# A change to a kernel

A Trainium2 kernel in Tile for eight cores. Each change is traced through the code before it is run; then its result is given, and at the end why.

## The inputs

From the reference program:

~~~python
kernel_name = 'mk_flamingo_gated_d1_seqx_r4_14b053'
~~~

The reference program's inputs, by name, type and shape, before any split over the cores:

~~~text
x: bfloat16 [32, 100, 256]
ctx_1024: bfloat16 [32, 361, 256]
g_xattn: bfloat16 [1]
g_ffn: bfloat16 [1]
L0_xattn_Wq: bfloat16 [256, 256]
L0_xattn_bq: bfloat16 [256]
L0_xattn_Wk: bfloat16 [256, 256]
L0_xattn_bk: bfloat16 [256]
L0_xattn_Wv: bfloat16 [256, 256]
L0_xattn_bv: bfloat16 [256]
L0_xattn_Wo: bfloat16 [256, 256]
L0_xattn_bo: bfloat16 [256]
L0_ffn_gate_weight: bfloat16 [8, 256]
L0_ffn_gate_bias: bfloat16 [8]
L0_ffn_up_weights: bfloat16 [8, 128, 256]
L0_ffn_down_weights: bfloat16 [8, 256, 128]
L0_ffn_shared_up_weight: bfloat16 [512, 256]
L0_ffn_shared_down_weight: bfloat16 [256, 512]
~~~

## The kernel

This version passes the check below.

~~~python
import numpy as np
import ml_dtypes
import concourse.tile as tile
from concourse import bass, mybir
BF = mybir.dt.bfloat16
F32 = mybir.dt.float32
ACT = mybir.ActivationFunctionType
ALU = mybir.AluOpType
AX = mybir.AxisListType
EIGHT = ("core_a", "core_b", "hbm")
GROUPS = [list(range(8))]
NB, SQ, SK, D, H = 4, 100, 361, 256, 16
KT = ((0, 121), (121, 120), (241, 120))
TT = ((0, 96), (96, 96), (192, 96), (288, 112))
def input_shard_spec():
    return {
        "x": (EIGHT, None, None),
        "ctx_1024": (EIGHT, None, None),
        "L0_ffn_up_weights": (EIGHT, None, None),
        "L0_ffn_down_weights": (EIGHT, None, None),
        "L0_ffn_shared_up_weight": (("core_a", "core_b"), "hbm"),
        "L0_ffn_shared_down_weight": ("hbm", ("core_a", "core_b")),
    }
def kernel(tc, ins, outs):
    nc = tc.nc
    out = outs[0].rearrange("b s d -> (b s) d").rearrange("(r t) d -> r t d", r=8)
    x = ins["x"].rearrange("b s d -> (b s) d")
    ctx = ins["ctx_1024"].rearrange("b s d -> (b s) d")
    ident_np = np.eye(128, dtype=np.float32).astype(ml_dtypes.bfloat16)
    p32 = np.arange(128) % 32
    mask_np = np.stack([(p32 < 16) * 0.25, (p32 >= 16) * 0.25], 1).astype(np.float32)
    ident_d = nc.inline_tensor(ident_np, name="ident_c")
    mask_d = nc.inline_tensor(mask_np, name="mask_c")
    with (
        tc.sbuf_pool(name="const", bufs=1) as cp,
        tc.sbuf_pool(name="work", bufs=2) as wp,
        tc.sbuf_pool(name="pp", bufs=3) as ppool,
        tc.psum_pool(name="scp", bufs=4) as scp,
        tc.psum_pool(name="avp", bufs=1) as avp,
        tc.psum_pool(name="gpp", bufs=3) as gpp,
    ):
        def gp(shape, dt=F32):
            return gpp.tile(shape, dt, name="gp", tag="gp")
        xall = cp.tile([128, 4, D], BF, name="xall")
        xq = cp.tile([100, 4, D], BF, name="xq")
        cg = [cp.tile([128, 3, D], BF, name=f"ctx{g}") for g in range(4)]
        wk, wq, wv, wo = (cp.tile([128, 2, D], BF, name=n) for n in ("wk", "wq", "wv", "wo"))
        ident = cp.tile([128, 128], BF, name="ident")
        mask = cp.tile([128, 2], F32, name="mask")
        bqk = cp.tile([128, 4], BF, name="bqk")
        gts = cp.tile([128, 2], BF, name="gts")
        gbias = cp.tile([128, 8], BF, name="gbias")
        wup = cp.tile([128, D], BF, name="wup")
        wdn = cp.tile([128, 2, 128], BF, name="wdn")
        wsu = cp.tile([128, 128], BF, name="wsu")
        wsd = cp.tile([128, 128], BF, name="wsd")
        gw = cp.tile([8, D], BF, name="gw")
        bvp = cp.tile([128, 2], BF, name="bvp")
        bor = cp.tile([1, D], BF, name="bor")
        def ctx_load(eng, g):
            if g < 3:
                eng.dma_start(out=cg[g][:], in_=ctx[g * 384:(g + 1) * 384, :].rearrange("(t p) d -> p t d", p=128))
            else:
                eng.dma_start(out=cg[3][:, 0:2, :], in_=ctx[1152:1408, :].rearrange("(t p) d -> p t d", p=128))
                eng.dma_start(out=cg[3][0:36, 2, :], in_=ctx[1408:1444, :])
        def w_load(eng, t, name):
            eng.dma_start(out=t[:], in_=ins[name].rearrange("(k p) d -> p k d", p=128))
        nc.sync.dma_start(out=xq[:, 0, :], in_=x[0:100, :])
        ctx_load(nc.scalar, 0)
        nc.scalar.preload_act_table_set("natural_log_exp_and_others")
        nc.sync.dma_start(out=ident[:], in_=ident_d[:, :])
        w_load(nc.sync, wk, "L0_xattn_Wk")
        w_load(nc.sync, wq, "L0_xattn_Wq")
        nc.gpsimd.dma_start(out=mask[:], in_=mask_d[:, :])
        nc.sync.dma_start(out=bqk[:, 2:4], in_=ins["L0_xattn_bk"].rearrange("(k p) -> p k", p=128))
        nc.sync.dma_start(out=bqk[:, 0:2], in_=ins["L0_xattn_bq"].rearrange("(k p) -> p k", p=128))
        w_load(nc.sync, wv, "L0_xattn_Wv")
        ctx_load(nc.sync, 1)
        nc.sync.dma_start(out=xq[:, 1:4, :], in_=x[100:400, :].rearrange("(t p) d -> p t d", p=100))
        nc.sync.dma_start(out=wup[:], in_=ins["L0_ffn_up_weights"].rearrange("e i h -> (e i) h"))
        nc.sync.dma_start(out=wdn[:], in_=ins["L0_ffn_down_weights"].rearrange("e (k p) i -> p (e k) i", p=128))
        nc.sync.dma_start(out=wsu[:], in_=ins["L0_ffn_shared_up_weight"][:, :])
        nc.sync.dma_start(out=wsd[:], in_=ins["L0_ffn_shared_down_weight"][:, :])
        ctx_load(nc.sync, 2)
        ctx_load(nc.sync, 3)
        for u in range(2):
            for c in range(2):
                r0 = c * 128 + u * 64
                nc.sync.dma_start(out=wo[c * 64:c * 64 + 64, u, :], in_=ins["L0_xattn_Wo"][r0:r0 + 64, :])
                nc.gpsimd.dma_start(out=bvp[c * 64:c * 64 + 64, u:u + 1], in_=ins["L0_xattn_bv"][r0:r0 + 64][:, None])
        nc.sync.dma_start(out=xall[:96, 0:3, :], in_=x[0:288, :].rearrange("(t p) d -> p t d", p=96))
        nc.sync.dma_start(out=xall[:112, 3, :], in_=x[288:400, :])
        nc.gpsimd.dma_start(out=bor[:], in_=ins["L0_xattn_bo"][None, :])
        nc.gpsimd.dma_start(out=gts[:, 0:1], in_=ins["g_xattn"][None, :].to_broadcast([128, 1]))
        nc.gpsimd.dma_start(out=gts[:, 1:2], in_=ins["g_ffn"][None, :].to_broadcast([128, 1]))
        nc.gpsimd.dma_start(out=gbias[:], in_=ins["L0_ffn_gate_bias"][None, :].to_broadcast([128, 8]))
        nc.gpsimd.dma_start(out=gw[:], in_=ins["L0_ffn_gate_weight"][:, :])
        ones = cp.tile([128, 2, 32], BF, name="ones")
        nc.vector.memset(ones[:], 0.0)
        nc.vector.memset(ones[:, 0, 0:16], 1.0)
        nc.vector.memset(ones[:, 1, 16:32], 1.0)
        onerow = cp.tile([1, 128], BF, name="onerow")
        nc.vector.memset(onerow[:], 1.0)
        vz = cp.tile([128, 12, 8, 64], BF, name="vz")
        vzu = vz[:].rearrange("p a h e -> p (a h e)").bitcast(mybir.dt.uint32)
        for j in range(4):
            nc.gpsimd.memset(vzu[:, j * 768:(j + 1) * 768], 0)
        epst = cp.tile([128, 1], F32, name="epst")
        nc.vector.memset(epst[:], 1e-5)
        sent = cp.tile([128, 4, 32], F32, name="sent")
        nc.gpsimd.memset(sent[:], 3.0e38)
        sfp = cp.tile([128, 4, 2, 8], F32, name="sfp")
        nc.gpsimd.memset(sfp[:], -3.0e38)
        def layernorm(src, n, dst):
            st = wp.tile([128, 6], F32, name="st", bufs=4)
            mv = wp.tile([128, 2], F32, name="mv", bufs=4)
            rs = wp.tile([128, 1], F32, name="rs", bufs=4)
            nc.vector.bn_stats(out=st[:n], in_=src)
            nc.vector.bn_aggr(out=mv[:n], in_=st[:n])
            nc.scalar.activation(rs[:n], mv[:n, 1:2], ACT.Ln, bias=epst[:n])
            nc.scalar.activation(rs[:n], rs[:n], ACT.Exp, scale=-0.5)
            nc.vector.tensor_scalar(out=dst, in0=src, scalar1=mv[:n, 0:1], scalar2=rs[:n], op0=ALU.subtract, op1=ALU.mult)
        tg = cp.tile([128, 2], F32, name="tg")
        xnT = cp.tile([128, 2, 400], BF, name="xnT")
        xns = [cp.tile([128, D], BF, name=f"xn{i}") for i in range(4)]
        qb = cp.tile([128, 2, 2, 400], BF, name="qb")
        def ln1_t(i):
            ps = gp([128, 2, 128], BF)
            for k in range(2):
                nc.tensor.transpose(ps[:, k, 0:100], xns[i][:100, k * 128:(k + 1) * 128], ident[:100, :100])
            nc.vector.tensor_copy(xnT[:, :, i * 100:i * 100 + 100], ps[:, :, 0:100])
        def qproj(lo, hi):
            for c in range(2):
                ps = gp([128, hi - lo])
                for k in range(2):
                    nc.tensor.matmul(ps[:], wq[:, k, c * 128:(c + 1) * 128], xnT[:, k, lo:hi], start=k == 0, stop=k == 1)
                nc.vector.scalar_tensor_tensor(
                    out=qb[:, c, :, lo:hi], in0=ps[:].unsqueeze(1).to_broadcast([128, 2, hi - lo]), scalar=bqk[:, c:c + 1],
                    in1=mask[:].unsqueeze(2).to_broadcast([128, 2, hi - lo]), op0=ALU.add, op1=ALU.mult)
        ctxT = cp.tile([128, 2, 1444], BF, name="ctxT")
        def ctx_group0():
            for k in range(2):
                ps = gp([128, 384], BF)
                for t in range(3):
                    nc.tensor.transpose(ps[:, t * 128:(t + 1) * 128], cg[0][:, t, k * 128:(k + 1) * 128], ident[:])
                if k == 0:
                    nc.vector.tensor_copy(ctxT[:, k, 0:384], ps[:])
                else:
                    nc.scalar.copy(ctxT[:, k, 0:384], ps[:])
        def ctx_group(g):
            w = 384 if g < 3 else 292
            ps = gp([128, 2, 384], BF)
            for t in range(3):
                n = min(128, w - t * 128)
                for k in range(2):
                    nc.tensor.transpose(ps[:, k, t * 128:t * 128 + n], cg[g][:n, t, k * 128:(k + 1) * 128], ident[:n, :n])
            nc.vector.tensor_copy(ctxT[:, :, g * 384:g * 384 + w], ps[:, :, 0:w])
        kT = cp.tile([128, 2, 1444], BF, name="kT")
        def kproj(b, c):
            if True:
                ps = gp([128, SK])
                for k in range(2):
                    nc.tensor.matmul(ps[:], wk[:, k, c * 128:(c + 1) * 128], ctxT[:, k, b * SK:(b + 1) * SK], start=k == 0, stop=k == 1)
                if c == 0 or b == 0:
                    nc.scalar.activation(kT[:, c, b * SK:(b + 1) * SK], ps[:], ACT.Identity, bias=bqk[:, 2 + c:3 + c])
                else:
                    nc.vector.tensor_scalar(out=kT[:, c, b * SK:(b + 1) * SK], in0=ps[:], scalar1=bqk[:, 2 + c:3 + c], scalar2=None, op0=ALU.add)
        def vproj(b, js):
            if True:
                ps = gp([128, len(js), D])
                for jj, j in enumerate(js):
                    k0, kn = KT[j]
                    for k in range(2):
                        nc.tensor.matmul(ps[:kn, jj, :], ctxT[:, k, b * SK + k0:b * SK + k0 + kn], wv[:, k, :], start=k == 0, stop=k == 1)
                kn = KT[js[0]][1]
                src = ps[:kn].rearrange("p j (h a d) -> p (j h) a d", h=8, a=2)
                dst = vz[:kn, b * 3 + js[0]:b * 3 + js[0] + len(js)].rearrange("p j h e -> p (j h) e")
                base = dst[:, :, 0:16]
                dst4 = bass.AP(tensor=base.tensor, offset=base.offset, ap=[base.ap[0], base.ap[1], [48, 2], base.ap[2]])
                nc.vector.tensor_copy(dst4, src)
        attnT = cp.tile([128, 2, 400], BF, name="attnT")
        live = {}
        def scores(m):
            b, j = m // 3, m % 3
            k0, kn = KT[j]
            scs = [scp.tile([128, 512], F32, name="sc") for _ in range(4)]
            p = ppool.tile([128, 4, 400], BF, name="p")
            for c in range(2):
                for i in range(4):
                    r = 32 * i
                    nc.tensor.matmul(
                        scs[i][:kn, c * 200:(c + 1) * 200],
                        kT[r:r + 32, c, b * SK + k0:b * SK + k0 + kn],
                        qb[r:r + 32, c, :, b * SQ:(b + 1) * SQ],
                        start=True, stop=True)
            for i in range(4):
                nc.scalar.activation(p[:kn, i], scs[i][:kn, 0:400], ACT.Exp)
            live[m] = p
        def avstep(m):
            b, j = m // 3, m % 3
            kn = KT[j][1]
            p = live.pop(m)
            if j == 0:
                live["av"] = avp.tile([128, 512], F32, name="av")
            av = live["av"]
            for u in range(2):
                for z in range(2):
                    for ab in range(2):
                        for c in range(2):
                            for i in range(2):
                                q = 32 * (2 * c + i)
                                o = av[q:q + 32, z * 256 + u * 100:z * 256 + u * 100 + 100]
                                w = vz[:kn, b * 3 + j, c * 4 + 2 * u + i, ab * 32:ab * 32 + 32] if z == 0 else ones[:kn, ab, :]
                                nc.tensor.matmul(o, w, p[:kn, 2 * u + i, c * 200 + ab * 100:c * 200 + ab * 100 + 100],
                                                 start=(j == 0 and u == 0 and z == 0 and ab == 0),
                                                 stop=(j == 2 and ab == 1), skip_group_check=True)
            if j == 2:
                lz = wp.tile([128, 200], F32, name="lz")
                rz = wp.tile([128, 200], F32, name="rz")
                nc.scalar.activation(lz[:], av[:, 256:456], ACT.Ln)
                nc.scalar.activation(rz[:], lz[:], ACT.Exp, scale=-1.0)
                nc.vector.tensor_tensor(out=attnT[:, :, b * SQ:(b + 1) * SQ], in0=av[:, 0:200].rearrange("p (u q) -> p u q", u=2),
                                        in1=rz[:].rearrange("p (u q) -> p u q", u=2), op=ALU.mult)
        fmine = cp.tile([128, 768], BF, name="fmine")
        fall = cp.tile([128, 8, 768], BF, name="fall")
        gT = cp.tile([128, 2, 8], BF, name="gT")
        bias = cp.tile([128, D], F32, name="bias")
        xb = cp.tile([128, 4, D], F32, name="xb")
        def ffn_weights():
            ps = gp([128, 768], BF)
            for k in range(2):
                nc.tensor.transpose(ps[:, k * 128:(k + 1) * 128], wup[:, k * 128:(k + 1) * 128], ident[:])
                nc.tensor.transpose(ps[:, 384 + k * 128:384 + (k + 1) * 128], wdn[:, k, :], ident[:])
            nc.tensor.transpose(ps[:, 256:384], wsu[:], ident[:])
            nc.tensor.transpose(ps[:, 640:768], wsd[:], ident[:])
            nc.vector.tensor_copy(fmine[:], ps[:])
            with tc.collective(replica_groups=GROUPS, shared_outs=[fall[:]], sems=1) as cc:
                inc = cc.remote_dma_broadcast_einops(fall[:], fmine[:], remote_sem=cc.sems[0], repeat="R p f -> S p R f")
                cc.wait_inc(cc.sems[0], 16, acquire=[fall[:]])
        def ffn_consts():
            ps = gp([128, 2, 8], BF)
            for k in range(2):
                nc.tensor.transpose(ps[:, k, :], gw[:, k * 128:(k + 1) * 128], ident[:8, :8])
            nc.vector.tensor_copy(gT[:], ps[:])
            bvb = cp.tile([128, 2, 128], BF, name="bvb")
            nc.vector.tensor_copy(bvb[:], bvp[:].unsqueeze(2).to_broadcast([128, 2, 128]))
            ps = gp([128, D])
            for u in range(2):
                nc.tensor.matmul(ps[:], bvb[:, u, :], wo[:, u, :], start=u == 0, stop=False)
            nc.tensor.matmul(ps[:], onerow[:], bor[:], start=False, stop=True)
            nc.vector.tensor_scalar(out=bias[:], in0=ps[:], scalar1=tg[:, 0:1], scalar2=None, op0=ALU.mult)
            for i, (t0, n) in enumerate(TT):
                nc.gpsimd.tensor_tensor(out=xb[:n, i, :], in0=xall[:n, i, :], in1=bias[:n], op=ALU.add)
        mine = cp.tile([128, 4, D], BF, name="mine")
        def ffn(i):
            t0, n = TT[i]
            ps = gp([128, D])
            for u in range(2):
                nc.tensor.matmul(ps[:n], attnT[:, u, t0:t0 + n], wo[:, u, :], start=u == 0, stop=u == 1)
            x1 = wp.tile([128, D], F32, name="x1", bufs=4)
            nc.vector.scalar_tensor_tensor(out=x1[:n], in0=ps[:n], scalar=tg[:n, 0:1], in1=xb[:n, i, :], op0=ALU.mult, op1=ALU.add)
            xn = wp.tile([128, D], BF, name="xn2")
            layernorm(x1[:n], n, xn[:n])
            yield
            ps = gp([128, 2, 128], BF)
            for k in range(2):
                nc.tensor.transpose(ps[:, k, 0:n], xn[:n, k * 128:(k + 1) * 128], ident[:n, :n])
            xT = wp.tile([128, 2, 128], BF, name="xT")
            nc.vector.tensor_copy(xT[:, :, 0:n], ps[:, :, 0:n])
            yield
            lg = gp([128, 8])
            for k in range(2):
                nc.tensor.matmul(lg[:n], xT[:, k, 0:n], gT[:, k, :], start=k == 0, stop=k == 1)
            sc = wp.tile([128, 8], F32, name="rsc")
            nc.scalar.activation(sc[:n], lg[:n], ACT.Exp, scale=-1.0)
            nc.vector.tensor_scalar(out=sc[:n], in0=sc[:n], scalar1=1.0, scalar2=None, op0=ALU.add)
            nc.vector.reciprocal(sc[:n], sc[:n])
            sf = sfp[:, i]
            nc.vector.tensor_tensor(out=sf[:n, :, 0:4], in0=sc[:n].rearrange("p (g e) -> p g e", g=2), in1=gbias[:n].rearrange("p (g e) -> p g e", g=2), op=ALU.add)
            t8 = wp.tile([128, 2, 8], F32, name="t8")
            for g in range(2):
                nc.vector.max(out=t8[:n, g, :], in_=sf[:n, g, :])
            gs = wp.tile([128, 2], F32, name="gs")
            nc.vector.tensor_tensor(out=gs[:n], in0=t8[:n, :, 0], in1=t8[:n, :, 1], op=ALU.add)
            mk = wp.tile([128, 8], F32, name="mk")
            for g in range(2):
                nc.vector.scalar_tensor_tensor(out=mk[:n, g * 4:g * 4 + 4], in0=gs[:n, 0:1].to_broadcast([n, 4]), scalar=gs[:n, 1:2],
                                               in1=sf[:n, g, 0:4], op0=ALU.is_ge if g == 0 else ALU.is_lt, op1=ALU.mult)
            m8 = sent[:, i]
            nc.vector.max(out=m8[:n, 0:8], in_=mk[:n])
            rp = wp.tile([128, 8], F32, name="rp")
            nc.vector.match_replace(out=rp[:n], in_to_replace=m8[:n].rearrange("p (a b) -> p a b", b=8)[:, :, 0:2], in_values=mk[:n], imm_value=-3.0e38)
            w8 = wp.tile([128, 8], F32, name="w8")
            ws = wp.tile([128, 1], F32, name="ws")
            nc.vector.scalar_tensor_tensor(out=w8[:n], in0=rp[:n], scalar=-3.0e38, in1=sc[:n], op0=ALU.is_equal, op1=ALU.mult, accum_out=ws[:n])
            nc.vector.tensor_scalar(out=ws[:n], in0=ws[:n], scalar1=1e-20, scalar2=0.4, op0=ALU.add, op1=ALU.mult)
            nc.vector.reciprocal(ws[:n], ws[:n])
            cw = wp.tile([128, 8], BF, name="cw")
            nc.vector.tensor_scalar(out=cw[:n], in0=w8[:n], scalar1=ws[:n], scalar2=None, op0=ALU.mult)
            rs = []
            for g in range(3):
                ps = gp([128, 4, 128])
                for e in range(4):
                    for k in range(2):
                        lw = fall[:, g * 4 + e, k * 128:(k + 1) * 128] if g < 2 else fall[:, 2 * e + k, 256:384]
                        nc.tensor.matmul(ps[:, e, 0:n], lw, xT[:, k, 0:n], start=k == 0, stop=k == 1)
                r = wp.tile([128, 4, 128], BF, name="r", bufs=6)
                nc.scalar.activation(r[:, :, 0:n], ps[:, :, 0:n], ACT.Relu)
                rr = wp.tile([128, 4, 128], BF, name="rr", bufs=6)
                eng = nc.vector if i == 3 else nc.gpsimd
                eng.tensor_tensor(out=rr[:, :, 0:n], in0=r[:, :, 0:n], in1=r[:, :, 0:n], op=ALU.mult)
                rs.append(rr)
                yield
            r2 = []
            for g in range(2):
                pc = gp([128, 4, 128])
                for e in range(4):
                    nc.tensor.matmul(pc[:, e, 0:n], cw[:n, g * 4 + e:g * 4 + e + 1].to_broadcast([n, 128]), ident[:n, :n], start=True, stop=True)
                t = wp.tile([128, 4, 128], BF, name="r2", bufs=4)
                nc.vector.tensor_tensor(out=t[:, :, 0:n], in0=rs[g][:, :, 0:n], in1=pc[:, :, 0:n], op=ALU.mult)
                r2.append(t)
            r2.append(rs[2])
            yield
            ps = gp([128, D])
            for gi, g in enumerate((2, 0, 1)):
                if gi == 1:
                    yield
                for e in range(4):
                    rw_ = fall[:, g * 4 + e, 384:640] if g < 2 else fall[:, 2 * e:2 * e + 2, 640:768]
                    nc.tensor.matmul(ps[:n], r2[g][:, e, 0:n], rw_, start=(gi == 0 and e == 0), stop=(gi == 2 and e == 3))
            nc.vector.scalar_tensor_tensor(out=mine[:n, i, :], in0=ps[:n], scalar=tg[:n, 1:2], in1=x1[:n], op0=ALU.mult, op1=ALU.add)
            yield
        gens = [ffn(i) for i in range(4)]
        F = lambda i: lambda: next(gens[i])
        C = lambda g: lambda: ctx_group(g)
        K = lambda b: lambda: (kproj(b, 0), kproj(b, 1))
        V = lambda b: lambda: (vproj(b, (0,)), vproj(b, (1, 2)))
        T = lambda i: lambda: ln1_t(i)
        W = lambda w: lambda: dmf(w)
        plan = [
            [K(1), ffn_weights, T(1), T(2), T(3)],
            [V(1), lambda: qproj(100, 400)],
            [C(2), W(512), ffn_consts],
            [K(2), W(512), F(0)],
            [V(2), W(256), F(0)],
            [F(0), C(3), F(0), F(0)],
            [K(3), F(1), F(0)],
            [V(3), F(0), F(1), F(0)],
            [F(1), F(1), F(1)],
            [W(512), F(2), F(1)],
            [F(1), F(2), F(1)],
            [F(2), F(2), F(2)],
            [F(3), W(1536), W(1024), F(3), W(256), F(3), F(2), F(3), F(3), F(2), F(2), W(1024), F(3), F(3), F(3)],
        ]
        with tc.manual_schedule(engines={mybir.EngineType.PE, mybir.EngineType.Activation, mybir.EngineType.DVE}):
            warm = cp.tile([128, 512], BF, name="warm")
            nc.vector.memset(warm[:], 0.0)
            wps = avp.tile([128, 512], F32, name="av")
            def dm(k, w=512):
                for _ in range(k):
                    nc.tensor.matmul(wps[:, 0:w], warm[:, 0:128], warm[:, 0:w], start=True, stop=True)
            dm(6)
            layernorm(xq[:, 0, :], 100, xns[0][:100])
            ctx_group0()
            ln1_t(0)
            dm(1)
            kproj(0, 0)
            kproj(0, 1)
            qproj(0, 100)
            dm(2)
            scores(0)
            vproj(0, (0,))
            vproj(0, (1, 2))
            ctx_group(1)
        with tc.manual_schedule(engines={mybir.EngineType.PE}):
            def dmf(w):
                ps = gp([128, 512])
                while w > 0:
                    k = min(w, 512)
                    nc.tensor.matmul(ps[:, 0:k], warm[:, 0:128], warm[:, 0:k], start=True, stop=True)
                    w -= k
            for i in range(1, 4):
                layernorm(xq[:, i, :], 100, xns[i][:100])
            nc.scalar.activation(tg[:], gts[:], ACT.Exp, scale=2.0)
            nc.vector.tensor_scalar(out=tg[:], in0=tg[:], scalar1=1.0, scalar2=None, op0=ALU.add)
            nc.vector.reciprocal(tg[:], tg[:])
            nc.vector.tensor_scalar(out=tg[:], in0=tg[:], scalar1=-2.0, scalar2=1.0, op0=ALU.mult, op1=ALU.add)
            for m in range(12):
                if m < 11:
                    scores(m + 1)
                avstep(m)
                for f in plan[m]:
                    f()
            for f in plan[12]:
                f()
        every = [cp.tile([128, 8, D], BF, name=f"every{i}") for i in range(4)]
        with tc.collective(replica_groups=GROUPS, shared_outs=[e[:] for e in every], sems=4) as cc:
            for i, (t0, n) in enumerate(TT):
                cc.remote_dma_broadcast_einops(every[i][:n], mine[:n, i, :], remote_sem=cc.sems[i], repeat="R p f -> S p R f")
            for i, (t0, n) in enumerate(TT):
                cc.wait_inc(cc.sems[i], 16, acquire=[every[i][:n]])
        for i, (t0, n) in enumerate(TT):
            nc.sync.dma_start(out=out[:, t0:t0 + n, :].rearrange("r p d -> p r d"), in_=every[i][:n])
~~~

## The check

Each version is built for the chip and then run in the instruction-level simulator with its race detector on. The run must end, and the outputs must be finite and agree with the reference within bounds. A version can fail by a data race, a semaphore race, a deadlock, NaN or inf, wrong values, a read of memory that it has not written, or a refusal by the build. The simulator fills memory that was never written with NaN and refuses most reads of bytes that still belong to an earlier tile. Tile gives a tile its slot at its first write; tiles of one tag take their slots in the order in which the code first writes them, while other ready work may be reordered; a deadlock over slots is found when the kernel is built. The race detector takes semaphore waits and drains, with what follows from them, as order. Queue order serves between TensorE's matmuls and transposes, except in the row-tile case below; on another engine it does not order a compute instruction's write after an earlier compute instruction's read, whatever the distance. It also counts as data races, when nothing orders them, two engines on one PSUM bank and 32-partition quadrant, reads included; two matmuls from different row tiles of one tiling mode into one bank and quadrant; and two Pool instructions in which different Q7 cores both read or both write the same 16 partitions, the cores being counted from each operand's start partition. A wait on an engine's compute instruction covers its earlier compute instructions. Most reads of SBUF or PSUM bytes last written under another tensor's name are refused, padding included.

## Change 1, to the kernel above

~~~diff
--- before.py
+++ after.py
@@ -105,6 +105,10 @@
         vzu = vz[:].rearrange("p a h e -> p (a h e)").bitcast(mybir.dt.uint32)
         for j in range(4):
             nc.gpsimd.memset(vzu[:, j * 768:(j + 1) * 768], 0)
+        lim = cp.tile([128, 1], F32, name="lim")
+        nc.gpsimd.memset(lim[:], 40.0)
+        one32 = cp.tile([128, 1], F32, name="one32")
+        nc.gpsimd.memset(one32[:], 1.0)
         epst = cp.tile([128, 1], F32, name="epst")
         nc.vector.memset(epst[:], 1e-5)
         sent = cp.tile([128, 4, 32], F32, name="sent")
@@ -219,8 +223,51 @@
                 rz = wp.tile([128, 200], F32, name="rz")
                 nc.scalar.activation(lz[:], av[:, 256:456], ACT.Ln)
                 nc.scalar.activation(rz[:], lz[:], ACT.Exp, scale=-1.0)
+                okm = wp.tile([128, 200], BF, name="okm")
+                cnt = wp.tile([128, 1], F32, name="cnt")
+                nc.vector.scalar_tensor_tensor(out=okm[:], in0=lz[:], scalar=0.0, in1=lim[:].to_broadcast([128, 200]),
+                                               op0=ALU.abs_max, op1=ALU.is_le, accum_out=cnt[:])
+                live["cnt"] = cnt
                 nc.vector.tensor_tensor(out=attnT[:, :, b * SQ:(b + 1) * SQ], in0=av[:, 0:200].rearrange("p (u q) -> p u q", u=2),
                                         in1=rz[:].rearrange("p (u q) -> p u q", u=2), op=ALU.mult)
+        def flag(b):
+            ps = gp([1, 1])
+            nc.tensor.matmul(ps[:], live.pop("cnt")[:], one32[:], start=True, stop=True)
+            fi = wp.tile([1, 1], mybir.dt.int32, name="fi")
+            nc.vector.tensor_copy(fi[:], ps[:])
+            live["fi"] = fi
+        def guard(b):
+            ok = nc.values_load(live.pop("fi")[:], engines=[mybir.EngineType.PE, mybir.EngineType.Activation, mybir.EngineType.DVE],
+                                min_val=0, max_val=25600)
+            with tc.If(ok < 25600):
+                exact_attention(b)
+        def exact_attention(b):
+            av = avp.tile([128, 512], F32, name="av")
+            qs = slice(b * SQ, (b + 1) * SQ)
+            for c in range(2):
+                for r4 in range(4):
+                    for ab in range(2):
+                        u, i = r4 // 2, r4 % 2
+                        r, q = 32 * r4, 32 * (2 * c + i)
+                        ps = gp([128, SK])
+                        nc.tensor.matmul(ps[:SQ], qb[r:r + 32, c, ab, qs], kT[r:r + 32, c, b * SK:(b + 1) * SK], start=True, stop=True)
+                        nm = wp.tile([SQ, 2], F32, name="nm")
+                        nc.vector.tensor_reduce(out=nm[:, 0:1], in_=ps[:SQ], axis=AX.X, op=ALU.max, negate=True)
+                        pe_ = wp.tile([SQ, SK], BF, name="pex")
+                        nc.scalar.activation(pe_[:], ps[:SQ], ACT.Exp, bias=nm[:, 0:1], accum_out=nm[:, 1:2])
+                        nc.vector.reciprocal(nm[:, 1:2], nm[:, 1:2])
+                        nc.vector.tensor_scalar(out=pe_[:], in0=pe_[:], scalar1=nm[:, 1:2], scalar2=None, op0=ALU.mult)
+                        pt = gp([128, 3, SQ], BF)
+                        pts = wp.tile([128, 3, SQ], BF, name="pts")
+                        for j, (k0, kn) in enumerate(KT):
+                            nc.tensor.transpose(pt[:kn, j, :], pe_[:, k0:k0 + kn], ident[:SQ, :SQ])
+                        nc.vector.tensor_copy(pts[:121, 0, :], pt[:121, 0, :])
+                        nc.vector.tensor_copy(pts[:120, 1:3, :], pt[:120, 1:3, :])
+                        for j, (k0, kn) in enumerate(KT):
+                            nc.tensor.matmul(av[q:q + 32, u * 100:u * 100 + 100], vz[:kn, b * 3 + j, c * 4 + r4, ab * 32:ab * 32 + 32],
+                                             pts[:kn, j, :], start=(u == 0 and ab == 0 and j == 0), stop=(ab == 1 and j == 2),
+                                             skip_group_check=True)
+            nc.vector.tensor_copy(attnT[:, :, qs], av[:, 0:200].rearrange("p (u q) -> p u q", u=2))
         fmine = cp.tile([128, 768], BF, name="fmine")
         fall = cp.tile([128, 8, 768], BF, name="fall")
         gT = cp.tile([128, 2, 8], BF, name="gT")
@@ -337,20 +384,22 @@
         V = lambda b: lambda: (vproj(b, (0,)), vproj(b, (1, 2)))
         T = lambda i: lambda: ln1_t(i)
         W = lambda w: lambda: dmf(w)
+        X = lambda b: lambda: flag(b)
+        G = lambda b: lambda: guard(b)
         plan = [
             [K(1), ffn_weights, T(1), T(2), T(3)],
             [V(1), lambda: qproj(100, 400)],
             [C(2), W(512), ffn_consts],
-            [K(2), W(512), F(0)],
+            [X(0), K(2), W(512), G(0), F(0)],
             [V(2), W(256), F(0)],
             [F(0), C(3), F(0), F(0)],
-            [K(3), F(1), F(0)],
+            [X(1), K(3), G(1), F(1), F(0)],
             [V(3), F(0), F(1), F(0)],
             [F(1), F(1), F(1)],
-            [W(512), F(2), F(1)],
+            [X(2), W(1024), G(2), F(2), F(1)],
             [F(1), F(2), F(1)],
             [F(2), F(2), F(2)],
-            [F(3), W(1536), W(1024), F(3), W(256), F(3), F(2), F(3), F(3), F(2), F(2), W(1024), F(3), F(3), F(3)],
+            [X(3), G(3), F(3), W(1536), W(1024), F(3), W(256), F(3), F(2), F(3), F(3), F(2), F(2), W(1024), F(3), F(3), F(3)],
         ]
         with tc.manual_schedule(engines={mybir.EngineType.PE, mybir.EngineType.Activation, mybir.EngineType.DVE}):
             warm = cp.tile([128, 512], BF, name="warm")
~~~

### Trace

1. The diff, hunk by hunk.
- Constants: `lim` and `one32`, [128, 1] F32 in `cp`, each filled by a gpsimd memset.
- `avstep`, the j == 2 branch: new `okm` [128, 200] BF and `cnt` [128, 1] F32 from `wp`. One VectorE instruction reads `lz` and `lim`; `live["cnt"]` is set.
- `flag(b)`: a `gp` tile [1, 1], an fp32 matmul of `cnt` with `one32`, a copy to int32 `fi`.
- `guard(b)`: `values_load` of `fi` on PE, Activation and DVE, then `tc.If(ok < 25600)` around `exact_attention(b)`.
- `exact_attention(b)`: one new tile `av` from `avp`, `gp` tiles `ps` and `pt` per head, and `nm`, `pex`, `pts` from `wp`. It reads `qb`, `kT`, `vz`, `ident` and writes `attnT`.
- `plan`: X and G entries in lists 3, 6, 9 and 12; the W amount in list 9 goes from 512 to 1024.

2. Constants. `lim` and `one32` are written whole on [128, 1] before any reader, each under its own name. `epst` and its neighbours are untouched. Two tiles of 4 bytes per partition, each padded to 32, are added, so no space sum is needed for them.

3. The count. `scalar_tensor_tensor(out=okm, in0=lz, scalar=0.0, in1=lim..., op0=ALU.abs_max, op1=ALU.is_le, accum_out=cnt)` yields 1.0 wherever |lz| <= 40, and `cnt` is the row sum. `lz` comes from `av[:, 256:456]`. Is every one of those 200 columns written on all 128 partitions? With z = 1 the columns are 256 + u*100 to +100, u = 0 and 1, and q = 32*(2c+i) takes 0, 32, 64, 96, so yes. The accumulator output is F32, as `ws` is, so a low-precision accumulation check has no object. Both inputs start at partition 0, so the quadrant rule for two SBUF inputs holds. Each partition gives 200.

4. The flag. `nc.tensor.matmul(ps[:], cnt, one32)` contracts 128 partitions with M = 1 and N = 1: 128 * 200 = 25600, exact in fp32, and within `max_val=25600`. The int32 copy is a VectorE read of PSUM and a write to SBUF, legal. The order of `cnt`: avstep(2) sets it, X(0) in list 3 pops it; avstep(5) sets the next one, after the pop. avstep(5) → X(1) in list 6, avstep(8) → X(2) in list 9, avstep(11) → X(3) in list 12. No key is lost. `fi` is set by X and popped by the G of the same list.

5. Are `attnT` readers later than the guard that may rewrite it? F(0) reads columns 0..95 of batch 0 and stands after G(0) in list 3. F(1) reads 96..191 and needs batches 0 and 1; it first runs after G(1) in list 6. F(2) reads 192..287, batches 1 and 2, after G(2) in list 9. F(3) reads 288..399 after G(3). Consistent in code order.

6. Operands inside `exact_attention`. The score matmul takes `qb[r:r+32, c, ab, qs]` (32 x 100) and `kT[r:r+32, c, ...]` (32 x 361), both at row r, giving [100, 361] fp32, 1444 bytes, inside one bank. The max is negated into `nm[:, 0:1]`; the exponential takes it as bias and sums into `nm[:, 1:2]`. Transposes give [121 or 120, 100] pieces at `pt[:kn, j, :]`, and `pts` is filled for rows 0..120 of j = 0 and 0..119 of j = 1, 2, exactly what `pts[:kn, j, :]` reads. For the output, u = 0, ab = 0, j = 0 begins each quadrant q: r4 = 0 gives q = 64c, r4 = 1 gives 64c + 32, each with start set at its first use, and u = 1 follows on fresh columns whose bits are clear. The arithmetic holds together.

7. PSUM room. The pools hold `scp` 4, `avp` 1, `gpp` 3: eight banks, all of PSUM. Hence `avp` has one slot, and every `av` tile shares it: `wps`, one per batch from `avstep`, and now one per `exact_attention`. Which of these are live when a guard stands in the stream?

8. Run the loop. m = 0, 1, 2 serve b = 0. avstep(0) makes batch 0's `av`, whose slot was last held by `wps`; the last `dm` stands before scores(0), so that release is clear. avstep(2), j = 2, reads batch 0's `av` by Ln and by the multiply into `attnT`, its last accessors.
m = 3: scores(4), then avstep(3) with b = 1, j = 0. `live["av"] = avp.tile(...)` is first written here by its matmuls with start set. Its remaining accessors are the matmuls of avstep(4) and avstep(5), and the Ln and multiply of avstep(5).
Then list 3 runs: X(0), K(2), W(512), G(0). G(0) calls `exact_attention(0)`, which takes `av = avp.tile([128, 512], F32, name="av")` and writes it by matmuls inside the If.

9. Can that tile get the slot? A slot is given at first write and freed by a release that depends on all accessors of the earlier tile. The holder is batch 1's `av`, and its accessors include avstep(4) at m = 4 and avstep(5) at m = 5. Those PE matmuls are written after G(0).

10. Might the scheduler move avstep(4) and avstep(5) ahead of the guard? The loop sits under `tc.manual_schedule(engines={mybir.EngineType.PE})`, which keeps PE in written order, and the If is one discrete unit holding PE instructions. So avstep(4) stays behind the If on PE, while the If waits for avstep(5)'s readers to free the slot. Tiles of one tag are first written in code order, so taking batch 2's tile earlier is no way out either. This is a cycle: the first `av` write in the If waits for the release, the release waits for avstep(5), and avstep(5) waits in the PE order for the If.

11. Does it matter that the branch is not taken at run time, since the count is 25600? The slot is assigned when the body is traced and scheduled, whatever `ok` is. The cycle therefore exists at build.

12. The other guards. G(1) in list 6 follows avstep(6), which opened batch 2's `av`; G(2) in list 9 follows avstep(9), which opened batch 3's. Both repeat the cycle. G(3) in list 12 follows avstep(11), with nothing open, and would be free. The `gp` tag does not add one at G(0): no generator has started, and `ps` and `pt` are consumed in each trip.

13. Ranking. The slot cycle of `av` at G(0) is certain on every schedule and is met while building. A refusal of `values_load` or the If by some builder rule under the manual schedule could come earlier, but no printed line shows one. The forecast is a deadlock over the single `avp` slot, found by the build.

Verdict before the run: it deadlocks (chance of passing: 4 in 100).

### Result

The version deadlocked.

~~~text
concourse.bass_interp.DeadlockException: Deadlock detected!
Tile av_632 (needed by I-631, BassTileConditionalBlock from kernel.py::242) is waiting for a slot of tag 'av' (without tag= or offset=, a tile's tag is its name) of pool 'avp' (bufs=1); all of that tag's slots are held by av_572.
If the tiles on a line above must be live at the same time, raise bufs= for their tag or give some of them another tag.
Core 0, ins I-923, InstMatmult from kernel.py::306 deadlocked waiting for instruction I-921, InstTensorCopy from kernel.py::270 to complete in instruction I-923
Core 0, ins I-923, InstMatmult from kernel.py::306 deadlocked waiting for instruction I-631, BassTileConditionalBlock from kernel.py::242 to start in instruction I-923
Core 0, ins I-923, InstMatmult from kernel.py::306 deadlocked waiting for instruction I-913, InstMatmult from kernel.py::263 to start in instruction I-923
Core 0, ins I-924, InstMatmult from kernel.py::306 deadlocked waiting for instruction I-921, InstTensorCopy from kernel.py::270 to complete in instruction I-924
Core 0, ins I-924, InstMatmult from kernel.py::306 deadlocked waiting for instruction I-923, InstMatmult from kernel.py::306 to start in instruction I-924
Core 0, ins I-924, InstMatmult from kernel.py::306 deadlocked waiting for instruction I-913, InstMatmult from kernel.py::263 to start in instruction I-924
Core 0, ins I-926, InstTensorScalarPtr from kernel.py::308 deadlocked waiting for instruction I-924, InstMatmult from kernel.py::306 to complete in instruction I-926
Core 0, ins I-926, InstTensorScalarPtr from kernel.py::308 deadlocked waiting for instruction I-913, InstMatmult from kernel.py::263 to start in instruction I-926
Core 0, ins I-931, InstBNStats from kernel.py::122 deadlocked waiting for instruction I-926, InstTensorScalarPtr from kernel.py::308 to complete in instruction I-931
Core 0, ins I-932, InstBNStatsAggregate from kernel.py::123 deadlocked waiting for instruction I-931
~~~

## Trying a fix

Step 10 found it: av_632, wanted by I-631, the `tc.If` at line 242 in G(0), needs the one `avp` slot; av_572 is batch 1's tile from avstep(3). Each X and G pair can stand before the next batch opens `av`, in lists 2, 5 and 8.

~~~diff
--- before.py
+++ after.py
@@ -390,12 +390,12 @@
             [K(1), ffn_weights, T(1), T(2), T(3)],
             [V(1), lambda: qproj(100, 400)],
-            [C(2), W(512), ffn_consts],
-            [X(0), K(2), W(512), G(0), F(0)],
+            [X(0), C(2), W(512), ffn_consts, G(0)],
+            [K(2), W(512), F(0)],
             [V(2), W(256), F(0)],
-            [F(0), C(3), F(0), F(0)],
-            [X(1), K(3), G(1), F(1), F(0)],
+            [X(1), F(0), C(3), F(0), F(0), G(1)],
+            [K(3), F(1), F(0)],
             [V(3), F(0), F(1), F(0)],
-            [F(1), F(1), F(1)],
-            [X(2), W(1024), G(2), F(2), F(1)],
+            [X(2), F(1), F(1), F(1), G(2)],
+            [W(1024), F(2), F(1)],
             [F(1), F(2), F(1)],
             [F(2), F(2), F(2)],
~~~

Guards 0 to 2 now follow avstep(2), (5) and (8), whose Ln and multiply end the open `av`; avstep(3), (6) and (9) come later. Every `attnT` reader still follows its guard. No `gp` tile is open there: F(0) and F(1) have each made five calls, before the sum split by a yield. What remains is a fault hidden behind the first, in the register load, the count or the arm's many rotating tiles; nothing printed shows one. Chance of passing: 77 in 100.

The patched version stopped with an error in the simulator.

~~~text
concourse.bass_interp.WorkerFailure: Worker process crashed during simulation: 1 (exit code 1), 2 (exit code 1), 3 (exit code 1), 4 (exit code 1), 5 (exit code 1), 6 (exit code 1), 7 (exit code 1), 8 (exit code 1)
Worker 1 raised NotImplementedError: DVE TensorScalarPtr wait:S[Pool_88]>=5 out=[dt.bfloat16@okm_526_set:[[200, 128], [1, 200]], dt.float32@cnt_527_set:[[1, 128], [1, 1]]] in=[dt.float32@lz_522_set:[[200, 128], [1, 200]], 0, dt.float32@lim_179_set:[[1, 128], [0, 200]]] op0=AluOpType.abs_max reverse0=False op1=AluOpType.is_le reverse1=False apply_transpose=False is_tensor_scalar_addr=False is_scalar_tensor_tensor=True is_tensor_tensor_scan=False negate_second_output=False  update:S[DVE_88]++1 layer=timed_kernel: abs_max has no VectorE implementation on trn2 (neuron-cc rejects it); use GpSimd
(The other workers' errors are in this exception's `raised`, and on stderr.)
~~~

### A second try, on top of the first

The first fault is gone: no slot message remains, and another that it hid shows. Worker 1 stops at the count in avstep's j == 2 branch, with out `okm_526_set`, `cnt_527_set` and in `lz_522_set`, `lim_179_set`: abs_max has no VectorE implementation on trn2. The change's `op0=ALU.abs_max` set it off, the only use printed. A repair can count |lz| <= 40 with VectorE operations. Comparing lz * lz with 1600 does: in fp32 the next value above 40 squares to about 1600.0003, more than one step of about 0.00012 above 1600, while a NaN or an infinity still fails the test. The sum takes the form that already serves for `ws`, a comparison as op0 and a multiply as op1; `lim` becomes the per-partition scalar and `one32` the broadcast factor.

~~~diff
--- before.py
+++ after.py
@@ -107,5 +107,5 @@
             nc.gpsimd.memset(vzu[:, j * 768:(j + 1) * 768], 0)
         lim = cp.tile([128, 1], F32, name="lim")
-        nc.gpsimd.memset(lim[:], 40.0)
+        nc.gpsimd.memset(lim[:], 1600.0)
         one32 = cp.tile([128, 1], F32, name="one32")
         nc.gpsimd.memset(one32[:], 1.0)
@@ -226,6 +226,8 @@
                 okm = wp.tile([128, 200], BF, name="okm")
                 cnt = wp.tile([128, 1], F32, name="cnt")
-                nc.vector.scalar_tensor_tensor(out=okm[:], in0=lz[:], scalar=0.0, in1=lim[:].to_broadcast([128, 200]),
-                                               op0=ALU.abs_max, op1=ALU.is_le, accum_out=cnt[:])
+                lsq = wp.tile([128, 200], F32, name="lsq")
+                nc.vector.tensor_tensor(out=lsq[:], in0=lz[:], in1=lz[:], op=ALU.mult)
+                nc.vector.scalar_tensor_tensor(out=okm[:], in0=lsq[:], scalar=lim[:], in1=one32[:].to_broadcast([128, 200]),
+                                               op0=ALU.is_le, op1=ALU.mult, accum_out=cnt[:])
                 live["cnt"] = cnt
                 nc.vector.tensor_tensor(out=attnT[:, :, b * SQ:(b + 1) * SQ], in0=av[:, 0:200].rearrange("p (u q) -> p u q", u=2),
~~~

Both VectorE instructions use only operations of kinds that the passing kernel runs: a multiply of two tensors, and a comparison times a tensor with an accumulator. All operands start at partition 0. `lsq` adds two slots of 800 bytes per partition. Each row should count 200, so `ok` is 25600 and the arm stays untaken. The remaining risk is what the stop hid: the [1, 1] fp32 matmul, the register load, and the If beside the collective. Chance of passing: 77 in 100.

The patched version passed the check.

The last run confirms both repairs together. The first was also run alone and got past the slot deadlock; the second was not tried alone, and nothing was run on a chip. The patch cures the slot cycle and keeps the guards. `K(2)`, `K(3)`, the `W(512)` of list 3 and the `W(1024)` of list 9 no longer stand between flag and guard; in list 2 `C(2)`, `W(512)` and `ffn_consts` do, in list 5 `C(3)` and generator steps do, and in list 8 generator steps do. The pass does not show that the fallback arm computes rightly, since no output prints `ok`. "F(0) and F(1) have each made five calls" holds for `F(0)` at `G(1)` and `F(1)` at `G(2)`; at `G(0)` neither has begun.

## Why change 1 failed

The deciding rules come from the check's text: a tile gets its slot at its first write, and a deadlock over slots is found at build. Before the change each batch's `av` was read for the last time at j == 2, and only then did the next batch write one, so a single slot was enough.

A second fault stood behind the first. An operation has to exist on the engine that is given it: by the simulator's message, abs_max has no VectorE implementation on trn2, and the compiler rejects it there too. The kernel had no such use before the change; its VectorE instructions with two operations used others, such as `ALU.is_equal` with `ALU.mult`.

On a chip. The build stops while the instructions are being ordered, so no program exists and nothing reaches a chip.

The trace in hindsight. The forecast was right, by the right cause. Steps 7 to 10 decided it and hold: one `avp` slot, batch 1's `av` open across `G(0)`, and `avstep(5)` behind the If in the PE order.

Step 12 holds where it says of the `gp` tag at `G(0)` "no generator has started", since list 3 puts `G(0)` before the first `F(0)`.

Step 3 is false where it says that the `ALU.abs_max` instruction "yields 1.0": on VectorE the operation is not implemented. The build stopped before this could show, and the first try's run brought it out. The step's coverage of the 200 columns on all 128 partitions holds.

Step 13 left open a refusal of `values_load` or the If. The patched version passes with both kept, which settles that doubt.

To carry over. When a fallback block is put between the steps of a running accumulation, check whether it takes a tile from a tag all of whose slots are held by tiles that work written after the block still reads or writes. Check too that each new operation exists on the engine that is given it, because a deadlock at build hides what the simulator would refuse.
